# A change to a kernel

A Trainium2 kernel in Tile. Each change is traced through the code before it is run; then its result is given, and at the end why.

## The inputs

The reference program's inputs, by name, type and shape:

~~~text
x: float32 [3327, 256]
adj: float32 [3327, 3327]
L0_gnn_W: float32 [256, 256]
L0_gnn_b: float32 [256]
L1_gnn_W_proj: float32 [256, 256]
L1_gnn_b_proj: float32 [256]
L1_gnn_W_gcn: float32 [256, 256]
L1_gnn_b_gcn: float32 [256]
L2_gnn_W: float32 [256, 256]
L3_gnn_W1: float32 [64, 256]
L3_gnn_W2: float32 [64, 64]
L3_gnn_W3: float32 [64, 256]
L3_gnn_U1: float32 [2, 256, 256]
L3_gnn_U2: float32 [2, 256, 256]
L3_gnn_ln_g: float32 [256]
L3_gnn_ln_b: float32 [256]
~~~

## The kernel

This version passes the check below. Parts that the changes do not touch are left out, as marked.

~~~python
# ... lines 1 to 3 stand in the diff
from concourse import mybir
from concourse.masks import make_identity
from concourse._compat import with_exitstack
F32 = mybir.dt.float32
I32 = mybir.dt.int32
I16 = mybir.dt.int16
U8 = mybir.dt.uint8
BF16 = mybir.dt.bfloat16
AF = mybir.ActivationFunctionType
ALU = mybir.AluOpType
AX = mybir.AxisListType
PSUM = bass.MemoryType.PSUM
N = 3327
D = 256
DA = 64
P = 128
T = 26
NP = T * P
LAST = N - (T - 1) * P
NC = D // P
TOPK = 700
TOP_P = 0.9
# ... lines 26 to 31 stand in the diff
    tc: tile.TileContext,
    x: bass.AP,
    adj: bass.AP,
    adj_t: bass.AP,
    w0t: bass.AP,
    b0: bass.AP,
    wp: bass.AP,
    bp: bass.AP,
    wg: bass.AP,
    bg: bass.AP,
    w2t: bass.AP,
    a1t: bass.AP,
    a2t: bass.AP,
    a3t: bass.AP,
    u1t: bass.AP,
    u2t: bass.AP,
    ln_g: bass.AP,
    ln_b: bass.AP,
    out: bass.AP,
):
# ... lines 52 to 66 stand in the diff
    def transposed(src, pool, name, relu=False):
        pt = ps_tr.tile([P, 4, P], F32, tag="tr", name=f"pt_{name}")
        for c in range(NC):
            nc.tensor.transpose(pt[:, c, :], src[:, c * P : (c + 1) * P], ident)
        dst = pool.tile([P, NC, P], F32, tag="xT", name=f"xT_{name}")
        nc.scalar.activation(dst, pt[:, :NC, :], AF.Relu if relu else AF.Copy)
        return dst
    def search(es, t_bits, top_bit, measure, target, pool, name):
        n = len(es)
        for b in range(top_bit, -1, -1):
            cand = pool.tile([P, 2], I32, tag="cand", name=f"cand_{name}_{b}")
            nc.vector.tensor_scalar(cand[:, :n], t_bits[:, :n], 1 << b, None, ALU.bitwise_or)
            got = pool.tile([P, 2], F32, tag="got", name=f"got_{name}_{b}")
            for j, e in enumerate(es):
                measure(e, cand[:, j : j + 1].bitcast(F32), got[:, j : j + 1])
            reached = pool.tile([P, 2], I32, tag="reached", name=f"reached_{name}_{b}")
            nc.vector.tensor_tensor(reached[:, :n], got[:, :n], target[:, :n], ALU.is_ge)
            nc.vector.scalar_tensor_tensor(
                t_bits[:, :n], reached[:, :n], b, t_bits[:, :n],
                ALU.logical_shift_left, ALU.bitwise_or,
            )
    def keep_first(e, t, n_tied, eq, rank):
# ... lines 89 to 114 stand in the diff
        wpool = lctx.enter_context(tc.tile_pool(name="wpool", bufs=1))
        slabs = lctx.enter_context(tc.tile_pool(name="slabs", bufs=3))
        work = lctx.enter_context(tc.tile_pool(name="work", bufs=3))
        small = lctx.enter_context(tc.tile_pool(name="small", bufs=4))
        xs = xp.tile([P, T, D], F32, name="xs")
        nc.gpsimd.memset(xs[:, T - 1, :], 0.0)
        half = (T - 1) // 2
        for a, b in ((0, half), (half, T - 1)):
            nc.sync.dma_start(
                xs[:, a:b, :], x[a * P : b * P, :].rearrange("(t p) d -> p t d", p=P)
            )
        nc.sync.dma_start(xs[:LAST, T - 1, :], x[(T - 1) * P :, :])
        def weight(src, name):
            w = wpool.tile([P, NC, D], F32, name=name)
            nc.scalar.dma_start(w, src.rearrange("(c p) e -> p c e", p=P))
            return w
        def row(src, pool, name):
            r = pool.tile([P, D], F32, name=name)
            nc.scalar.dma_start(r, src.partition_broadcast(P))
            return r
        w0s, wps, wgs, w2s = (weight(w, n) for w, n in ((w0t, "w0s"), (wp, "wps"), (wg, "wgs"), (w2t, "w2s")))
        b0s, bps, bgs = (row(b, wpool, n) for b, n in ((b0, "b0s"), (bp, "bps"), (bg, "bgs")))
        counts = xp.tile([P, T], F32, name="counts")
        def load_slab(m, name):
            s = slabs.tile([P, T, P], F32, tag="slab", name=f"slab_{name}_{m}")
            nc.sync.dma_start(s, adj_t[m])
            return s
        def slab_times(s, rhs, width, name):
            acc = ps_acc.tile([P, 512], F32, tag="acc", name=f"acc_{name}")
            for k in range(T):
                nc.tensor.matmul(
                    acc[:, :width], s[:, k, :], rhs[:, k, :width], start=(k == 0), stop=(k == T - 1)
                )
            return acc
        mv = [xp.tile([P, T, 2], F32, name=f"mv{i}") for i in range(4)]
        rstd = [xp.tile([P, T], F32, name=f"rstd{i}") for i in range(4)]
        def row_stats(layer, m):
            st = small.tile([P, 6], F32, tag="st", name=f"st_{layer}_{m}")
            nc.vector.bn_stats(st, xs[:, m, :])
            nc.vector.bn_aggr(mv[layer][:, m, :], st)
        def finish_stats(layer):
            r = rstd[layer]
            nc.vector.tensor_scalar(r, mv[layer][:, :, 1], EPS, None, ALU.add)
            nc.scalar.activation(r, r, AF.Sqrt)
            nc.vector.reciprocal(r, r)
        def normalised(layer, m, dst):
            nc.vector.tensor_scalar(
                dst, xs[:, m, :], mv[layer][:, m, 0:1], rstd[layer][:, m : m + 1],
                ALU.subtract, ALU.mult,
            )
        def normed_T(layer, m):
            xn = work.tile([P, D], F32, tag="xn", name=f"xn_{layer}_{m}")
            normalised(layer, m, xn)
            return transposed(xn, work, f"{layer}_{m}", relu=True)
        def project(hT, w, name):
            acc = ps_acc.tile([P, 512], F32, tag="acc", name=f"prj_{name}")
            for c in range(NC):
                nc.tensor.matmul(acc[:, :D], hT[:, c, :], w[:, c, :], start=(c == 0), stop=(c == NC - 1))
            return acc[:, :D]
        for m in range(T):
            row_stats(0, m)
        finish_stats(0)
        rhs0 = xp.tile([P, T, D + 1], F32, tag="rhs", name="rhs0")
        nc.gpsimd.memset(rhs0[:, :, D : D + 1], 1.0)
        for m in range(T):
            pr = project(normed_T(0, m), w0s, f"0_{m}")
            nc.vector.tensor_tensor(rhs0[:, m, :D], pr, b0s, ALU.add)
        for m in range(T):
            s = load_slab(m, "0")
            acc = slab_times(s, rhs0, D + 1, f"l0_{m}")
            pos = work.tile([P, T, P], BF16, tag="pos", name=f"pos_{m}", bufs=2)
# ... lines 186 to 194 stand in the diff
        finish_stats(1)
        nc.vector.reciprocal(rinv, rs)
        nc.scalar.activation(dinv, rs, AF.Sqrt)
# ... lines 198 to 207 stand in the diff
        for m in range(T):
            pr = project(normed_T(1, m), wps, f"1_{m}")
            h2 = work.tile([P, D], F32, tag="h2", name=f"h2_{m}")
            nc.vector.tensor_tensor(h2, pr, bps, ALU.add)
            nc.scalar.activation(h2, h2, AF.Tanh)
            pr2 = project(transposed(h2, work, f"h2_{m}"), wgs, f"1g_{m}")
            nc.vector.tensor_copy(rhs1[:, m, :D], pr2)
        def finish1(m, acc):
            y = work.tile([P, D], F32, tag="y", name=f"y1_{m}")
            nc.vector.tensor_tensor(y, acc[:, :D], bgs, ALU.add)
            nc.vector.scalar_tensor_tensor(xs[:, m, :], y, 0.0, xs[:, m, :], ALU.max, ALU.add)
        def filtered(a):
            nc.vector.scalar_tensor_tensor(a, a, 0.0, a, ALU.max, ALU.mult)
            nc.scalar.activation(a, a, AF.Tanh)
        most_v = nc.values_load(flag[0:1, 0:1])
        with tc.If(most_v > TOPK) as cmp:
            with tc.tile_pool(name="tk", bufs=2) as tk, tc.tile_pool(name="tk1", bufs=1) as tk1:
                junk = tk1.tile([P, NP], U8, name="tk_junk")
                eq = tk1.tile([P, NP], U8, name="tk_eq")
                rank = tk1.tile([P, NP], I16, name="tk_rank")
                k_all = tk1.tile([P, 2], F32, name="k_all")
                nc.vector.memset(k_all, float(TOPK))
                def count(e, t, c):
                    nc.vector.tensor_scalar(junk, e, t, None, ALU.is_ge, ALU.add, accum_out=c)
                for m in range(T):
                    n = P if m < T - 1 else LAST
                    e = tk.tile([P, NP], F32, tag="tk_e", name=f"tk_e_{m}")
                    if n < P:
                        nc.gpsimd.memset(e, 0.0)
                    else:
                        nc.gpsimd.memset(e[:, N:], 0.0)
                    nc.sync.dma_start(e[:n, :N], adj[m * P : m * P + n, :])
                    filtered(e)
                    t_bits = tk.tile([P, 2], I32, tag="tk_t", name=f"tk_t_{m}")
                    nc.vector.memset(t_bits, 0)
                    search([e], t_bits, 29, count, k_all, small, f"tk_{m}")
                    t = t_bits[:, 0:1].bitcast(F32)
                    nc.vector.tensor_scalar(eq, e, t, None, ALU.is_equal)
                    above = small.tile([P, 1], F32, tag="above", name=f"tk_above_{m}")
                    nc.vector.tensor_scalar(junk, e, t, None, ALU.is_gt, ALU.add, accum_out=above)
                    nc.vector.scalar_tensor_tensor(e, e, t, e, ALU.is_gt, ALU.mult)
# ... lines 249 to 255 stand in the diff
                filtered(s.rearrange("p k m -> p (k m)"))
                finish1(m, slab_times(s, rhs1, D, f"l1_{m}"))
        for m in range(T):
            row_stats(2, m)
        finish_stats(2)
        rhs2 = xp.tile([P, T, D + 1], F32, tag="rhs", name="rhs2")
        for m in range(T):
            pr = project(normed_T(2, m), w2s, f"2_{m}")
            nc.vector.tensor_scalar(rhs2[:, m, :D], pr, dinv[:, m : m + 1], None, ALU.mult)
        for m in range(T):
            s = load_slab(m, "2")
            acc = slab_times(s, rhs2, D, f"l2_{m}")
            y = work.tile([P, D], F32, tag="y", name=f"y2_{m}")
            nc.vector.tensor_tensor(y, acc[:, :D], rhs2[:, m, :D], ALU.add)
            nc.vector.tensor_scalar(y, y, dinv[:, m : m + 1], 0.0, ALU.mult, ALU.max)
            nc.vector.tensor_tensor(xs[:, m, :], xs[:, m, :], y, ALU.add)
# ... lines 272 to 451 stand in the diff
    import concourse.tile as _tile
    from concourse import mybir as _mybir
    from concourse.bass_utils import run_bass_kernel_spmd as _run
    a = {k: _np.asarray(v) for k, v in inputs.items()}
    padded = _np.zeros((NP, NP), a["adj"].dtype)
    padded[:N, :N] = a["adj"]
    given = {
        "x": a["x"],
        "adj": a["adj"],
        "adj_t": padded.reshape(T, P, T, P).transpose(0, 3, 2, 1),
        "w0t": a["L0_gnn_W"].T,
        "b0": a["L0_gnn_b"],
        "wp": a["L1_gnn_W_proj"],
        "bp": a["L1_gnn_b_proj"],
        "wg": a["L1_gnn_W_gcn"],
        "bg": a["L1_gnn_b_gcn"],
        "w2t": a["L2_gnn_W"].T,
        "a1t": a["L3_gnn_W1"].T,
        "a2t": a["L3_gnn_W2"].T,
        "a3t": a["L3_gnn_W3"].T,
        "u1t": a["L3_gnn_U1"].transpose(0, 2, 1),
        "u2t": a["L3_gnn_U2"].transpose(0, 2, 1),
# ... lines 474 to 478 left out
    for name, v in given.items():
        v = _np.ascontiguousarray(v)
        arrays[f"in_{name}_dram"] = v
        args.append(
            nc.dram_tensor(f"in_{name}_dram", v.shape, _mybir.dt.from_np(v.dtype), kind="ExternalInput").ap()
        )
    args.append(nc.dram_tensor("out_0_dram", (N, D), _mybir.dt.float32, kind="ExternalOutput").ap())
# ... lines 486 to 489 left out
~~~

## The check

Each version is built for the chip and then run in the instruction-level simulator with its race detector on. The run must end, and the outputs must be finite and agree with the reference within bounds. A version can fail by a data race, a semaphore race, a deadlock, NaN or inf, wrong values, a read of memory that it has not written, or a refusal by the build. The simulator fills memory that was never written with NaN and refuses most reads of bytes that still belong to an earlier tile. Tile gives a tile its slot at its first write; tiles of one tag take their slots in the order in which the code first writes them, while other ready work may be reordered; a deadlock over slots is found when the kernel is built.

## Change 1, to the kernel above

~~~diff
--- before.py
+++ after.py
@@ -1,3 +1,4 @@
+import math
 from contextlib import ExitStack
 import concourse.bass as bass
 import concourse.tile as tile
@@ -26,6 +27,11 @@
 EPS = 1e-5
 LOW = 12
 HIGH = T - LOW
+Z90 = 1.2815516
+PDF90 = 0.1754983
+AIM = 20.0
+ROUNDS = 5
+ROUNDING = 4e-6
 @with_exitstack
 def kernel_body(
     ctx: ExitStack,
@@ -52,15 +58,17 @@
     nc = tc.nc
     const = ctx.enter_context(tc.tile_pool(name="const", bufs=1))
     ps_tr = ctx.enter_context(tc.tile_pool(name="ps_tr", bufs=2, space=PSUM))
-    ps_acc = ctx.enter_context(tc.tile_pool(name="ps_acc", bufs=3, space=PSUM))
-    ps_row = ctx.enter_context(tc.tile_pool(name="ps_row", bufs=3, space=PSUM))
+    ps_acc = ctx.enter_context(tc.tile_pool(name="ps_acc", bufs=2, space=PSUM))
+    ps_row = ctx.enter_context(tc.tile_pool(name="ps_row", bufs=2, space=PSUM))
     dram = ctx.enter_context(tc.tile_pool(name="dram", bufs=1, space=bass.MemoryType.DRAM))
     ident = const.tile([P, P], F32, name="ident")
     make_identity(nc, ident)
     ones = const.tile([P, 1], F32, name="ones")
     nc.gpsimd.memset(ones, 1.0)
     x3_dram = dram.tile([P, T, D], F32, name="x3_dram")
-    h3 = const.tile([P, T, D + 1], F32, name="h3")
+    z_dram = dram.tile([P, T, D], F32, name="z_dram")
+    hT_dram = dram.tile([P, T, NC, P], F32, name="hT_dram")
+    h3 = const.tile([P, T, D], F32, name="h3")
     rs = const.tile([P, T], F32, name="rs")
     rinv = const.tile([P, T], F32, name="rinv")
     dinv = const.tile([P, T], F32, name="dinv")
@@ -89,26 +97,31 @@
         nc.vector.tensor_tensor_scan(rank, eq, eq, 0.0, ALU.add, ALU.max)
         nc.vector.scalar_tensor_tensor(eq, rank, n_tied, eq, ALU.is_lt, ALU.mult)
         nc.vector.scalar_tensor_tensor(e, eq, t, e, ALU.mult, ALU.add)
-    def rows_times(e, rhs, width, pool, name):
-        acc = ps_acc.tile([P, 512], F32, tag="acc", name=f"acc_{name}")
-        groups = [range(g, min(g + 4, T)) for g in range(0, T, 4)]
+    GROUPS = [range(g, min(g + 4, T)) for g in range(0, T, 4)]
+    def rows_times_steps(acc, e, rhs, pool, name):
+        width = rhs.shape[2]
         def turn(g):
             pt = ps_tr.tile([P, 4, P], F32, tag="tr", name=f"pt_{name}_{g}")
-            blocks = groups[g]
+            blocks = GROUPS[g]
             for j, k in enumerate(blocks):
                 nc.tensor.transpose(pt[:, j, :], e[:, k * P : (k + 1) * P], ident)
-            eT = pool.tile([P, 4, P], F32, tag="eT", name=f"eT_{name}_{g}")
-            nc.scalar.copy(eT[:, : len(blocks), :], pt[:, : len(blocks), :])
+            eT = pool.tile([P, 4, P], F32, tag="eT", name=f"eT_{name}_{g}", bufs=3)
+            with tc.high_priority():
+                nc.scalar.copy(eT[:, : len(blocks), :], pt[:, : len(blocks), :])
             return eT
-        nxt = turn(0)
-        for g, blocks in enumerate(groups):
-            eT = nxt
-            if g + 1 < len(groups):
-                nxt = turn(g + 1)
+        ready = [turn(0), turn(1)]
+        for g, blocks in enumerate(GROUPS):
+            if g + 2 < len(GROUPS):
+                ready.append(turn(g + 2))
             for j, k in enumerate(blocks):
                 nc.tensor.matmul(
-                    acc[:, :width], eT[:, j, :], rhs[:, k, :width], start=(k == 0), stop=(k == T - 1)
+                    acc[:, :width], ready[g][:, j, :], rhs[:, k, :], start=(k == 0), stop=(k == T - 1)
                 )
+            yield g
+    def rows_times(e, rhs, pool, name):
+        acc = ps_acc.tile([P, 512], F32, tag="acc", name=f"acc_{name}")
+        for _ in rows_times_steps(acc, e, rhs, pool, name):
+            pass
         return acc
     with ExitStack() as lctx:
         xp = lctx.enter_context(tc.tile_pool(name="xp", bufs=1))
@@ -186,9 +199,9 @@
             nc.vector.tensor_scalar(pos, s, 0.0, None, ALU.is_gt)
             part = work.tile([P, P], F32, tag="part", name=f"part_{m}")
             nc.vector.tensor_reduce(part, pos.rearrange("p k m -> p m k"), AX.X, ALU.add)
-            pc = ps_row.tile([P, 512], F32, tag="row", name=f"pc_{m}")
-            nc.tensor.matmul(pc[:, :1], part, ones, start=True, stop=True)
-            nc.vector.tensor_copy(counts[:, m : m + 1], pc[:, :1])
+            pc = ps_row.tile([P, 2, 512], F32, tag="row", name=f"pc_{m}")
+            nc.tensor.matmul(pc[:, 0, :1], part, ones, start=True, stop=True)
+            nc.vector.tensor_copy(counts[:, m : m + 1], pc[:, 0, :1])
             nc.vector.tensor_tensor(xs[:, m, :], xs[:, m, :], acc[:, :D], ALU.add)
             nc.vector.tensor_scalar(rs[:, m : m + 1], acc[:, D : D + 1], 1.0, None, ALU.add)
             row_stats(1, m)
@@ -198,10 +211,10 @@
         nc.vector.reciprocal(dinv, dinv)
         most = small.tile([P, 1], F32, name="most")
         nc.vector.tensor_reduce(most, counts, AX.X, ALU.max)
-        pm = ps_row.tile([P, 512], F32, tag="row", name="pm")
-        nc.tensor.transpose(pm[:1, :P], most, ident)
+        pm = ps_row.tile([P, 2, 512], F32, tag="row", name="pm")
+        nc.tensor.transpose(pm[:1, 0, :P], most, ident)
         most1 = small.tile([1, 1], F32, name="most1")
-        nc.vector.tensor_reduce(most1, pm[:1, :P], AX.X, ALU.max)
+        nc.vector.tensor_reduce(most1, pm[:1, 0, :P], AX.X, ALU.max)
         flag = xp.tile([1, 1], I32, name="flag")
         nc.vector.tensor_copy(flag, most1)
         rhs1 = xp.tile([P, T, D + 1], F32, tag="rhs", name="rhs1")
@@ -249,7 +262,7 @@
                     tied = small.tile([P, 1], F32, tag="tied", name=f"tk_tied_{m}")
                     nc.vector.tensor_scalar(tied, above, -1.0, TOPK + 1.0, ALU.mult, ALU.add)
                     keep_first(e, t, tied, eq, rank)
-                    finish1(m, rows_times(e, rhs1, D, work, f"tk_{m}"))
+                    finish1(m, rows_times(e, rhs1[:, :, :D], work, f"tk_{m}"))
         with cmp.Else():
             for m in range(T):
                 s = load_slab(m, "1")
@@ -272,180 +285,455 @@
             nc.scalar.dma_start(x3_dram[:, m, :], xs[:, m, :])
             row_stats(3, m)
         finish_stats(3)
-        nc.gpsimd.memset(h3[:, :, D : D + 1], 1.0)
-        for m in range(T):
-            normalised(3, m, h3[:, m, :D])
-            nc.vector.tensor_scalar(h3[:, m, :D], h3[:, m, :D], 0.0, None, ALU.max)
+        for m in range(T):
+            normalised(3, m, h3[:, m, :])
+            nc.vector.tensor_scalar(h3[:, m, :], h3[:, m, :], 0.0, None, ALU.max)
+    def only_exp_and_ln():
+        tc.keep_in_program_order(nc.scalar.preload_act_table_set("natural_log_exp_and_others"))
+    only_exp_and_ln()
     big = ctx.enter_context(tc.tile_pool(name="big", bufs=1))
     keys = ctx.enter_context(tc.tile_pool(name="keys", bufs=2))
     ep = ctx.enter_context(tc.tile_pool(name="ep", bufs=3))
-    slabs3 = ctx.enter_context(tc.tile_pool(name="slabs3", bufs=2))
-    w3 = ctx.enter_context(tc.tile_pool(name="w3", bufs=3))
+    slabs3 = ctx.enter_context(tc.tile_pool(name="slabs3", bufs=3))
+    w3 = ctx.enter_context(tc.tile_pool(name="w3", bufs=2))
     sm3 = ctx.enter_context(tc.tile_pool(name="sm3", bufs=4))
-    xf1 = big.tile([P, T, D], F32, name="xf1")
-    xa1 = big.tile([P, T, D + 1], F32, name="xa1")
-    nc.gpsimd.memset(xa1[:, :, D : D + 1], 1.0)
-    junk = big.tile([P, NP], U8, name="junk")
-    eq = big.tile([P, NP], U8, name="eq")
-    rank = big.tile([P, NP], I16, name="rank")
-    a1s = big.tile([P, NC, DA], F32, name="a1s")
+    fs = big.tile([P, T, D], F32, name="fs")
+    vs = big.tile([P, T, D], F32, name="vs")
+    qT = big.tile([P, T * P], F32, name="qT")
+    QUARTERS = (0, 7, 14, 20, 26)
+    w = big.tile([P, 7 * P], F32, name="w")
+    junk = w.bitcast(U8)[:, :NP]
+    junk_a = big.tile([P, NP], U8, name="junk_a")
+    def column(value, name):
+        c = big.tile([P, 1], F32, name=name)
+        nc.gpsimd.memset(c, value)
+        return c
+    tiny = column(1e-5, "tiny")
+    ln_z = column(math.log(Z90), "ln_z")
+    a1s = sm3.tile([P, NC, DA], F32, name="a1s", bufs=1)
     nc.scalar.dma_start(a1s, a1t.rearrange("(c p) e -> p c e", p=P))
-    a2s = big.tile([DA, 2, DA], F32, name="a2s")
+    a2s = sm3.tile([DA, DA], F32, name="a2s", bufs=1)
+    nc.scalar.dma_start(a2s, a2t)
     a3s = big.tile([P, NC, 2, DA], F32, name="a3s")
     for i in range(2):
-        nc.scalar.dma_start(a2s[:, i, :], a2t)
         nc.scalar.dma_start(a3s[:, :, i, :], a3t.rearrange("(c p) e -> p c e", p=P))
     u1s = big.tile([P, 2, NC, D], F32, name="u1s")
     nc.scalar.dma_start(u1s, u1t.rearrange("s (c p) e -> p s c e", p=P))
-    u2s = big.tile([P, 2, NC, D], F32, name="u2s")
-    nc.scalar.dma_start(u2s, u2t.rearrange("s (c p) e -> p s c e", p=P))
+    u2s = big.tile([P, NC, 2, D], F32, name="u2s")
+    for i in range(2):
+        nc.scalar.dma_start(u2s[:, :, i, :], u2t[i].rearrange("(c p) e -> p c e", p=P))
     gs = big.tile([P, D], F32, name="gs")
     nc.scalar.dma_start(gs, ln_g.partition_broadcast(P))
     bs = big.tile([P, D], F32, name="bs")
     nc.scalar.dma_start(bs, ln_b.partition_broadcast(P))
-    def add_keys(kT, xT, m):
-        pk = ps_acc.tile([P, 512], F32, tag="acc", name=f"pk_{kT.name}_{m}")
+    a12s = big.tile([P, NC, 2, DA], F32, name="a12s")
+    pw = ps_tr.tile([P, 4, P], F32, tag="tr", name="pt_w1")
+    for c in range(NC):
+        nc.tensor.transpose(pw[:DA, c, :], a1s[:, c, :], ident)
+    w1s = w3.tile([DA, NC, P], F32, tag="xT", name="w1s")
+    nc.scalar.copy(w1s, pw[:DA, :NC, :])
+    p12 = ps_acc.tile([P, 512], F32, tag="acc", name="p12")
+    for c in range(NC):
+        nc.tensor.matmul(p12[:, c * DA : (c + 1) * DA], w1s[:, c, :], a2s, start=True, stop=True)
+    for i in range(2):
+        nc.scalar.copy(a12s[:, :, i, :], p12[:, : NC * DA].rearrange("p (c e) -> p c e", c=NC))
+    halves = big.tile([P, P], F32, name="halves")
+    for i in range(2):
+        nc.vector.tensor_tensor(
+            halves[:, i * DA : (i + 1) * DA], ident[:, :DA], ident[:, DA:], ALU.add
+        )
+    ones_sq = big.tile([P, P], F32, name="ones_sq")
+    nc.gpsimd.memset(ones_sq, 1.0)
+    real = big.tile([P, 1], F32, name="real")
+    nc.vector.tensor_scalar(real, ident[:, LAST : LAST + 1], -1.0, 1.0, ALU.mult, ALU.add)
+    def add_node(kT, ksum, xT, m, name):
+        acc = ps_acc.tile([P, 512], F32, tag="acc", name=f"pkq_{name}")
+        for i, w12 in enumerate((a3s, a12s)):
+            for c in range(NC):
+                nc.tensor.matmul(
+                    acc[:, i * P : (i + 1) * P], w12[:, c].rearrange("p i e -> p (i e)"), xT[:, c, :],
+                    start=(c == 0), stop=(c == NC - 1),
+                )
+        r, col = (0, m) if m < LOW else (DA, m - LOW)
+        n = P if m < T - 1 else LAST
+        with tc.high_priority():
+            nc.scalar.activation(
+                kT[r : r + DA, col * P : col * P + n], acc[r : r + DA, :n], AF.Copy,
+                accum_out=ksum[r : r + DA, m : m + 1],
+            )
+            nc.scalar.copy(qT[:, m * P : (m + 1) * P], acc[:, P : 2 * P])
+    def new_keys(name):
+        kT = keys.tile([P, HIGH * P], F32, tag="kT", name=f"kT_{name}")
+        ksum = keys.tile([P, T], F32, tag="ksum", name=f"ksum_{name}")
+        nc.gpsimd.memset(ksum, 0.0)
+        return kT, ksum
+    def centre(kT, ksum, name):
+        total = sm3.tile([P, 1], F32, tag="ktotal", name=f"ktotal_{name}")
+        nc.vector.tensor_reduce(total, ksum, AX.X, ALU.add)
+        pk = ps_acc.tile([P, 512], F32, tag="acc", name=f"pk_mean_{name}")
+        nc.tensor.matmul(pk[:, :1], halves, total, start=True, stop=True)
+        mean = sm3.tile([P, 1], F32, tag="kmean", name=f"kmean_{name}")
+        nc.vector.tensor_scalar(mean, pk[:, :1], -1.0 / N, None, ALU.mult)
+        for r, n in ((0, LOW * P), (DA, N - LOW * P)):
+            k = kT[r : r + DA, :n]
+            nc.vector.tensor_scalar(k, k, mean[r : r + DA, :], None, ALU.add)
+    def query(xT, dst, name):
+        pq = ps_acc.tile([P, 512], F32, tag="acc", name=f"pq_{name}")
         for c in range(NC):
             nc.tensor.matmul(
-                pk[:, :P], a3s[:, c].rearrange("p i e -> p (i e)"), xT[:, c, :],
+                pq[:, :P], a12s[:, c].rearrange("p i e -> p (i e)"), xT[:, c, :],
                 start=(c == 0), stop=(c == NC - 1),
             )
-        r, col = (0, m) if m < LOW else (DA, m - LOW)
-        nc.scalar.copy(kT[r : r + DA, col * P : (col + 1) * P], pk[r : r + DA, :P])
-    def queries(xT, name):
-        p1 = ps_acc.tile([P, 512], F32, tag="acc", name=f"p1_{name}")
-        for c in range(NC):
-            nc.tensor.matmul(p1[:DA, :P], a1s[:, c, :], xT[:, c, :], start=(c == 0), stop=(c == NC - 1))
-        q1 = w3.tile([DA, P], F32, tag="q1", name=f"q1_{name}")
-        nc.scalar.copy(q1, p1[:DA, :P])
-        p2 = ps_acc.tile([P, 512], F32, tag="acc", name=f"p2_{name}")
-        nc.tensor.matmul(p2[:, :P], a2s.rearrange("p i e -> p (i e)"), q1, start=True, stop=True)
-        qT = w3.tile([P, P], F32, tag="qT", name=f"qT_{name}")
-        nc.scalar.copy(qT, p2[:, :P])
-        return qT
-    def scores(step, m, xa, kT, target):
+        nc.scalar.copy(dst, pq[:, :P])
+    CHUNKS = (NP - 256) // 1024
+    def logits_steps(kT, q, e, name, evict):
+        main = e[:, : CHUNKS * 1024].rearrange("p (h c n) -> p h c n", h=2, n=512)
+        for c in range(CHUNKS + 1):
+            pl = ps_row.tile([P, 2, 512], F32, tag="row", name=f"pl_{name}_{c}")
+            if c < CHUNKS:
+                for h in range(2):
+                    nc.tensor.matmul(
+                        pl[:, h, :], q[h * DA : (h + 1) * DA, :],
+                        kT[h * DA : (h + 1) * DA, c * 512 : (c + 1) * 512],
+                        start=True, stop=True,
+                    )
+                evict(c, main[:, :, c, :], pl)
+                yield c
+            else:
+                n = N - CHUNKS * 1024
+                nc.tensor.matmul(
+                    pl[:, 0, :n], q[DA:, :], kT[DA:, c * 512 : c * 512 + n], start=True, stop=True
+                )
+                evict(c, e[:, CHUNKS * 1024 : N], pl[:, 0, :n])
+                yield c
+    def scores(step, m, kT):
         name = f"{step}_{m}"
-        xT = transposed(xa[:, m, :], w3, f"q_{name}")
-        qT = queries(xT, name)
         e = ep.tile([P, NP], F32, tag="e", name=f"e_{name}")
         nc.gpsimd.memset(e[:, N:], 0.0)
-        for r, first, end in ((0, 0, LOW * P), (DA, LOW * P, N)):
-            for n0 in range(first, end, 512):
-                w = min(512, end - n0)
-                pl = ps_row.tile([P, 512], F32, tag="row", name=f"pl_{name}_{n0}")
+        parts = sm3.tile([P, CHUNKS + 1], F32, tag="parts", name=f"parts_{name}")
+        def evict(c, dst, src):
+            nc.scalar.activation(dst, src, AF.Exp, accum_out=parts[:, c : c + 1])
+        return e, parts, logits_steps(kT, qT[:, m * P : (m + 1) * P], e, name, evict)
+    def search_fast(step, m, e, parts, st):
+        name = f"{step}_{m}"
+        def s(tag, width=1):
+            bufs = (6 if tag == "den" else 2) if width < 32 else 1
+            return sm3.tile([P, width], F32, tag=tag, name=f"{tag}_{name}", bufs=bufs)
+        total, mean, lnv, c, t = s("total"), s("mean"), s("lnv"), s("c"), s("t")
+        nc.vector.tensor_reduce(total, parts, AX.X, ALU.add)
+        nc.scalar.activation(mean, total, AF.Ln, scale=1.0 / N)
+        nc.scalar.activation(lnv, mean, AF.Ln, bias=tiny, scale=2.0)
+        nc.scalar.activation(c, lnv, AF.Exp, bias=ln_z, scale=0.5)
+        nc.vector.scalar_tensor_tensor(t, mean, 2.0, c, ALU.mult, ALU.subtract)
+        nc.scalar.activation(t, t, AF.Exp)
+        target = st["target"][:, m : m + 1]
+        nc.vector.tensor_scalar(target, total, TOP_P, None, ALU.mult)
+        rest, rate = s("rest"), s("rate")
+        nc.vector.tensor_tensor(rest, total, target, ALU.subtract)
+        nc.vector.reciprocal(rate, total)
+        nc.vector.scalar_tensor_tensor(rate, rate, -1.0 / (PDF90 * Z90), c, ALU.mult, ALU.mult)
+        short, sign, u, t1 = s("short"), s("sign"), s("u0"), s("t1")
+        nc.scalar.activation(junk_a, e, AF.Relu, scale=-1.0, bias=t, accum_out=short)
+        nc.scalar.activation(junk_a, e, AF.Sign, scale=-1.0, bias=t, accum_out=sign)
+        nc.vector.tensor_scalar(u, sign, 0.5, NP / 2 - AIM, ALU.mult, ALU.add)
+        nc.vector.scalar_tensor_tensor(u, u, t, short, ALU.mult, ALU.subtract)
+        nc.vector.tensor_scalar(u, u, rest, t, ALU.subtract, ALU.mult)
+        nc.vector.scalar_tensor_tensor(t1, u, rate, t, ALU.mult, ALU.add)
+        t = t1
+        got, u, t2 = s("got"), s("u1"), s("t2")
+        nc.vector.scalar_tensor_tensor(junk, e, t, e, ALU.is_lt, ALU.mult, accum_out=got)
+        nc.vector.scalar_tensor_tensor(u, t, -AIM, got, ALU.mult, ALU.add)
+        nc.vector.tensor_scalar(u, u, rest, t, ALU.subtract, ALU.mult)
+        nc.vector.scalar_tensor_tensor(t2, u, rate, t, ALU.mult, ALU.add)
+        t = t2
+        below, first, cand = s("below", 4), s("first"), s("cand", 8 * T)
+        for g in range(4):
+            a, b = QUARTERS[g : g + 2]
+            eg = e[:, a * P : b * P]
+            nc.vector.scalar_tensor_tensor(
+                w[:, : (b - a) * P], eg, t, eg, ALU.is_lt, ALU.mult, accum_out=below[:, g : g + 1]
+            )
+            for k in range(a, b):
+                nc.vector.max(cand[:, 8 * k : 8 * k + 8], w[:, (k - a) * P : (k - a + 1) * P])
+        nc.vector.tensor_reduce(first, below, AX.X, ALU.add)
+        nc.vector.tensor_tensor(first, total, first, ALU.subtract)
+        v = s("v", 8 * ROUNDS)
+        for k in range(ROUNDS):
+            nc.vector.max(v[:, 8 * k : 8 * k + 8], cand)
+            if k + 1 < ROUNDS:
+                left = s(f"cand{k % 2}", 8 * T)
+                nc.vector.match_replace(left, v[:, 8 * k : 8 * k + 8], cand, 0.0)
+                cand = left
+        cum, out = s("cum", 8 * ROUNDS), s("out", 8 * ROUNDS)
+        nc.vector.tensor_tensor_scan(cum, v, v, first, ALU.add, ALU.max)
+        nc.vector.scalar_tensor_tensor(out, cum, target, v, ALU.subtract, ALU.is_ge)
+        nc.vector.scalar_tensor_tensor(out, out, t, v, ALU.mult, ALU.max)
+        least = st["least"][:, m : m + 1]
+        nc.vector.tensor_reduce(least, out, AX.X, ALU.min)
+        nc.vector.scalar_tensor_tensor(
+            e, e, least, e, ALU.is_ge, ALU.mult, accum_out=st["kept"][:, m : m + 1]
+        )
+        den = s("den")
+        nc.vector.reciprocal(den, st["kept"][:, m : m + 1])
+        return den
+    def new_state(step):
+        return {
+            k: sm3.tile([P, T], F32, tag=f"all_{k}", name=f"all_{k}_{step}", bufs=1)
+            for k in ("target", "least", "kept")
+        }
+    def failed(step, st):
+        ok, x = (
+            sm3.tile([P, T], F32, tag=f"{t}_all", name=f"{t}_{step}", bufs=1) for t in ("ok", "x")
+        )
+        nc.vector.scalar_tensor_tensor(
+            ok, st["target"], 1.0 - ROUNDING, st["kept"], ALU.mult, ALU.is_le
+        )
+        nc.vector.tensor_tensor(x, st["kept"], st["least"], ALU.subtract)
+        nc.vector.scalar_tensor_tensor(x, st["target"], 1.0 + ROUNDING, x, ALU.mult, ALU.is_gt)
+        nc.vector.tensor_tensor(ok, ok, x, ALU.mult)
+        nc.vector.tensor_scalar(ok, ok, -1.0, 1.0, ALU.mult, ALU.add)
+        nc.vector.tensor_tensor(ok[:, T - 1 :], ok[:, T - 1 :], real, ALU.mult)
+        pf = ps_acc.tile([P, 512], F32, tag="acc", name=f"pf_{step}")
+        nc.tensor.matmul(pf[:, :T], ones_sq, ok, start=True, stop=True)
+        flags = sm3.tile([1, T + 1], I32, tag="flags", name=f"flags_{step}", bufs=1)
+        nc.vector.tensor_copy(flags[:, :T], pf[:1, :T])
+        most3 = sm3.tile([1, 1], F32, tag="most3", name=f"most3_{step}")
+        nc.vector.tensor_reduce(most3, pf[:1, :T], AX.X, ALU.max)
+        nc.vector.tensor_copy(flags[:, T:], most3)
+        return flags
+    def propagated_steps(acc, step, m, xf):
+        h = T // 2
+        for g in range(2):
+            s = slabs3.tile([P, h, P], F32, tag="slab3", name=f"slab3_{step}_{m}_{g}")
+            nc.sync.dma_start(s, adj_t[m, :, g * h : (g + 1) * h, :])
+            if m // h == g:
+                nc.gpsimd.tensor_tensor(s[:, m - g * h, :], s[:, m - g * h, :], ident, ALU.add)
+            for j in range(h):
+                k = g * h + j
+                nc.tensor.matmul(acc[:, :D], s[:, j, :], xf[:, k, :], start=(k == 0), stop=(k == T - 1))
+                yield k
+    def new_acc(name):
+        return ps_acc.tile([P, 512], F32, tag="acc", name=name)
+    def run(steps, at=None):
+        for k in steps:
+            for what in (at or {}).get(k, ()):
+                what()
+    class AttentionOfFirstStep:
+        def __init__(self, m, acc, den, name):
+            self.m, self.name = m, name
+            self.xa = w3.tile([P, D], F32, tag="xa", name=f"xa_{name}")
+            with tc.high_priority():
+                nc.scalar.activation(self.xa, acc[:, :D], AF.Copy, scale=den)
+        def turn(self):
+            with tc.high_priority():
+                self.xT = transposed(self.xa, w3, f"a_{self.name}")
+        def node(self):
+            add_node(kT1, ksum1, self.xT, self.m, f"1_{self.name}")
+        def values(self):
+            m = self.m
+            acc = new_acc(f"u2_{self.name}")
+            for c in range(NC):
                 nc.tensor.matmul(
-                    pl[:, :w], qT[r : r + DA, :], kT[r : r + DA, n0 - first : n0 - first + w],
-                    start=True, stop=True,
+                    acc, self.xT[:, c, :], u2s[:, c].rearrange("p s e -> p (s e)"),
+                    start=(c == 0), stop=(c == NC - 1),
                 )
-                nc.scalar.copy(e[:, n0 : n0 + w], pl[:, :w])
-        top = sm3.tile([P, 1], F32, tag="top", name=f"top_{name}")
+            z = w3.tile([P, D], F32, tag="z", name=f"z0_{self.name}")
+            with tc.high_priority():
+                nc.scalar.copy(vs[:, m, :], acc[:, D:])
+                nc.vector.tensor_tensor(z, acc[:, :D], h3[:, m, :], ALU.add)
+            nc.sync.dma_start(z_dram[:, m, :], z)
+    class PropagationOfFirstStep:
+        def __init__(self, m, acc):
+            self.m = m
+            self.xf = w3.tile([P, D], F32, tag="xf", name=f"xf_{m}")
+            with tc.high_priority():
+                nc.scalar.activation(self.xf, acc[:, :D], AF.Copy, scale=rinv[:, m : m + 1])
+            self.hT = w3.tile([P, NC, P], F32, tag="hT", name=f"hT_{m}")
+            nc.sync.dma_start(self.hT, hT_dram[:, m])
+        def turn(self):
+            with tc.high_priority():
+                self.xT = transposed(self.xf, w3, f"f_{self.m}")
+        def sums(self):
+            acc = new_acc(f"u1_{self.m}")
+            parts = [(xT[:, c, :], u1s[:, s, c, :]) for s, xT in enumerate((self.hT, self.xT)) for c in range(NC)]
+            for i, (xT, u) in enumerate(parts):
+                nc.tensor.matmul(acc[:, :D], xT, u, start=(i == 0), stop=(i == len(parts) - 1))
+            with tc.high_priority():
+                nc.scalar.copy(fs[:, self.m, :], acc[:, :D])
+    def finish3(m, y, acc, name):
+        z = w3.tile([P, D], F32, tag="z", name=f"z1_{name}")
+        nc.sync.dma_start(z, z_dram[:, m, :])
+        x3 = w3.tile([P, D], F32, tag="xf", name=f"x3_{name}")
+        nc.sync.dma_start(x3, x3_dram[:, m, :])
+        nc.gpsimd.tensor_tensor(z, z, y, ALU.add)
+        with tc.high_priority():
+            nc.vector.scalar_tensor_tensor(z, acc[:, :D], rinv[:, m : m + 1], z, ALU.mult, ALU.add)
+        st = sm3.tile([P, 6], F32, tag="st3", name=f"st3_{name}")
+        nc.vector.bn_stats(st, z)
+        mv3 = sm3.tile([P, 2], F32, tag="mv3", name=f"mv3_{name}")
+        nc.vector.bn_aggr(mv3, st)
+        r, y = (sm3.tile([P, 1], F32, tag=t, name=f"{t}_{name}") for t in ("r3", "rr3"))
+        nc.vector.tensor_scalar(r, mv3[:, 1:2], EPS, -0.5, ALU.add, ALU.pow)
+        nc.vector.tensor_scalar(y, mv3[:, 1:2], EPS, r, ALU.add, ALU.mult)
+        nc.vector.scalar_tensor_tensor(y, y, -0.5, r, ALU.mult, ALU.mult)
+        nc.vector.scalar_tensor_tensor(r, y, 1.5, r, ALU.add, ALU.mult)
+        nc.vector.tensor_scalar(z, z, mv3[:, 0:1], r, ALU.subtract, ALU.mult)
+        nc.gpsimd.tensor_tensor(z, z, gs, ALU.mult)
+        nc.gpsimd.tensor_tensor(z, z, bs, ALU.add)
+        nc.gpsimd.tensor_tensor(z, z, x3, ALU.add)
+        n = P if m < T - 1 else LAST
+        nc.sync.dma_start(out[m * P : m * P + n, :], z[:n, :])
+    def attention_of_second_step(m, acc, den, name):
+        y = w3.tile([P, D], F32, tag="xa", name=f"y_{name}")
+        with tc.high_priority():
+            nc.scalar.activation(y, acc[:, :D], AF.Copy, scale=den)
+        return y
+    def mass(e, t, s):
+        nc.vector.scalar_tensor_tensor(junk, e, t, e, ALU.is_ge, ALU.mult, accum_out=s)
+    def general(step, m, kT, gen):
+        name = f"g_{step}_{m}"
+        if step == 0:
+            q = w3.tile([P, NC, P], F32, tag="hT", name=f"q_{name}")[:, 0, :]
+            query(transposed(h3[:, m, :], w3, f"q_{name}"), q, name)
+        else:
+            q = qT[:, m * P : (m + 1) * P]
+        e = ep.tile([P, NP], F32, tag="e", name=f"e_{name}")
+        nc.gpsimd.memset(e[:, N:], 0.0)
+        run(logits_steps(kT, q, e, name, lambda c, dst, src: nc.scalar.copy(dst, src)))
+        def s(tag, width=1, dtype=F32):
+            return gen.tile([P, width], dtype, tag=tag, name=f"{tag}_{name}")
+        top, total, target = s("top"), s("gtotal"), s("gtarget", 2)
         nc.vector.tensor_reduce(top, e[:, :N], AX.X, ALU.max)
         nc.vector.tensor_scalar(top, top, -1.0, 0.5, ALU.mult, ALU.add)
-        total = sm3.tile([P, 1], F32, tag="total", name=f"total_{name}")
         nc.scalar.activation(e[:, :N], e[:, :N], AF.Exp, bias=top, accum_out=total)
-        nc.vector.tensor_scalar(target, total, TOP_P, None, ALU.mult)
-        return e, xT
-    def mass(e, t, s):
-        nc.vector.scalar_tensor_tensor(junk, e, t, e, ALU.is_ge, ALU.mult, accum_out=s)
-    def nucleus(e, t, target, name):
-        above = sm3.tile([P, 1], F32, tag="above3", name=f"above_{name}")
-        tied = sm3.tile([P, 1], F32, tag="tied3", name=f"tied_{name}")
+        nc.vector.tensor_scalar(target[:, 0:1], total, TOP_P, None, ALU.mult)
+        t_bits = s("t_bits", 2, I32)
+        nc.vector.memset(t_bits, 0x38000000)
+        search([e], t_bits, 26, mass, target, gen, name)
+        t = t_bits[:, 0:1].bitcast(F32)
+        above, tied = s("above3"), s("tied3")
+        rank, eq = (
+            slabs3.tile([P, T // 2, P], F32, tag="slab3", name=f"{t}_{name}").rearrange("p k m -> p (k m)")
+            for t in ("rank", "eq")
+        )
+        rank, eq = rank.bitcast(I16), eq.bitcast(U8)[:, :NP]
         nc.vector.tensor_scalar(eq, e, t, None, ALU.is_equal)
         nc.vector.scalar_tensor_tensor(e, e, t, e, ALU.is_gt, ALU.mult, accum_out=above)
         nc.vector.reciprocal(tied, t)
-        nc.vector.tensor_tensor(above, target, above, ALU.subtract)
+        nc.vector.tensor_tensor(above, target[:, 0:1], above, ALU.subtract)
         nc.vector.tensor_tensor(tied, above, tied, ALU.mult)
         nc.vector.tensor_scalar(tied, tied, 0.5, 1.0, ALU.max, ALU.add)
         keep_first(e, t, tied, eq, rank)
-    def propagated(step, m, xf):
-        acc = ps_acc.tile([P, 512], F32, tag="acc", name=f"xf_{step}_{m}")
-        nc.tensor.matmul(acc[:, :D], ident, xf[:, m, :D], start=True, stop=False)
-        for g in range(2):
-            h = T // 2
-            s = slabs3.tile([P, h, P], F32, tag="slab3", name=f"slab3_{step}_{m}_{g}")
-            nc.sync.dma_start(s, adj_t[m, :, g * h : (g + 1) * h, :])
-            for j in range(h):
-                k = g * h + j
-                nc.tensor.matmul(acc[:, :D], s[:, j, :], xf[:, k, :D], start=False, stop=(k == T - 1))
-        return acc
-    def finish3(m, xaT1, xf2, xa2):
-        parts = [
-            (xaT1, u2s[:, 0]),
-            (transposed(xf1[:, m, :], w3, f"f1_{m}"), u1s[:, 0]),
-            (transposed(xf2, w3, f"f2_{m}"), u1s[:, 1]),
-            (transposed(xa2, w3, f"a2_{m}"), u2s[:, 1]),
-        ]
-        acc = ps_acc.tile([P, 512], F32, tag="acc", name=f"z_{m}")
-        nc.tensor.matmul(acc[:, :D], ident, h3[:, m, :D], start=True, stop=False)
-        for i, (xT, u) in enumerate(parts):
-            for c in range(NC):
-                nc.tensor.matmul(
-                    acc[:, :D], xT[:, c, :], u[:, c, :], start=False, stop=(i == 3 and c == NC - 1)
-                )
-        x3 = w3.tile([P, D], F32, tag="x3", name=f"x3_{m}")
-        nc.sync.dma_start(x3, x3_dram[:, m, :])
-        st = sm3.tile([P, 6], F32, tag="st3", name=f"st3_{m}")
-        nc.vector.bn_stats(st, acc[:, :D])
-        mv3 = sm3.tile([P, 2], F32, tag="mv3", name=f"mv3_{m}")
-        nc.vector.bn_aggr(mv3, st)
-        sd = sm3.tile([P, 1], F32, tag="sd", name=f"sd_{m}")
-        nc.vector.tensor_scalar(sd, mv3[:, 1:2], EPS, None, ALU.add)
-        nc.scalar.activation(sd, sd, AF.Sqrt)
-        nc.vector.reciprocal(sd, sd)
-        y = w3.tile([P, D], F32, tag="y3", name=f"y3_{m}")
-        nc.vector.tensor_scalar(y, acc[:, :D], mv3[:, 0:1], sd, ALU.subtract, ALU.mult)
-        nc.gpsimd.tensor_tensor(y, y, gs, ALU.mult)
-        nc.gpsimd.tensor_tensor(y, y, bs, ALU.add)
-        nc.gpsimd.tensor_tensor(y, y, x3, ALU.add)
-        n = P if m < T - 1 else LAST
-        nc.sync.dma_start(out[m * P : m * P + n, :], y[:n, :])
-    kT = keys.tile([P, HIGH * P], F32, tag="kT", name="kT_0")
-    for m in range(T):
-        add_keys(kT, transposed(h3[:, m, :], w3, f"k_0_{m}"), m)
-    def scores_for(step, m, xa, kT, targets):
-        p, j = divmod(m, 2)
-        if j == 0:
-            targets[p] = sm3.tile([P, 2], F32, tag="target", name=f"target_{step}_{p}")
-        return scores(step, m, xa, kT, targets[p][:, j : j + 1])
-    for step in range(2):
-        xf, xa = (h3, h3) if step == 0 else (xf1, xa1)
-        if step == 0:
-            kT_next = keys.tile([P, HIGH * P], F32, tag="kT", name="kT_1")
-        targets = {}
-        made = {m: scores_for(step, m, xa, kT, targets) for m in range(2)}
-        for p in range(T // 2):
-            pair = (2 * p, 2 * p + 1)
-            t_bits = sm3.tile([P, 2], I32, tag="t_bits", name=f"t_{step}_{p}")
-            nc.vector.memset(t_bits, 0x38000000)
-            search([made[m][0] for m in pair], t_bits, 26, mass, targets[p], sm3, f"{step}_{p}")
-            new_f = {}
-            for m in pair:
-                acc = propagated(step, m, xf)
-                new_f[m] = xf1[:, m, :] if step == 0 else w3.tile(
-                    [P, D], F32, tag="xf2", name=f"xf2_{m}"
-                )
-                nc.scalar.activation(new_f[m], acc[:, :D], AF.Copy, scale=rinv[:, m : m + 1])
-            for j, m in enumerate(pair):
-                if m + 2 < T:
-                    ahead = m + 2
-                    if j == 0:
-                        made[ahead] = scores_for(step, ahead, xa, kT, targets)
-                e, xT = made.pop(m)
-                nucleus(e, t_bits[:, j : j + 1].bitcast(F32), targets[p][:, j : j + 1], f"{step}_{m}")
-                acc = rows_times(e, xa, D + 1, w3, f"a_{step}_{m}")
-                if j == 1 and m + 2 < T:
-                    made[ahead] = scores_for(step, ahead, xa, kT, targets)
-                den = sm3.tile([P, 1], F32, tag="den", name=f"den_{step}_{m}")
-                nc.vector.reciprocal(den, acc[:, D : D + 1])
-                if step == 0:
-                    nc.scalar.activation(xa1[:, m, :D], acc[:, :D], AF.Copy, scale=den)
-                    add_keys(kT_next, transposed(xa1[:, m, :], w3, f"k_1_{m}"), m)
-                else:
-                    xa2 = w3.tile([P, D], F32, tag="xa2", name=f"xa2_{m}")
-                    nc.scalar.activation(xa2, acc[:, :D], AF.Copy, scale=den)
-                    finish3(m, xT, new_f[m], xa2)
-        if step == 0:
-            kT = kT_next
+        kept, den = s("gkept"), s("gden")
+        nc.scalar.activation(junk_a, e, AF.Copy, accum_out=kept)
+        nc.vector.reciprocal(den, kept)
+        return e, den
+    def if_failed(step, flags, body):
+        n_failed = nc.values_load(flags[0:1, T : T + 1])
+        with tc.If(n_failed > 0):
+            with tc.tile_pool(name=f"gen{step}", bufs=1) as gen:
+                for m in range(T):
+                    n_here = nc.values_load(flags[0:1, m : m + 1])
+                    with tc.If(n_here > 0):
+                        body(m, gen)
+    kT0, ksum0 = new_keys("0")
+    kT1, ksum1 = new_keys("1")
+    AHEAD = 3
+    LATE = 3
+    in_order = {mybir.EngineType.PE}
+    with tc.manual_schedule(engines=in_order):
+        turned = {}
+        def turn_h(m):
+            turned[m] = transposed(h3[:, m, :], w3, f"k_0_{m}")
+            nc.sync.dma_start(hT_dram[:, m], turned[m])
+        turn_h(0)
+        for m in range(T):
+            if m + 1 < T:
+                turn_h(m + 1)
+            add_node(kT0, ksum0, turned.pop(m), m, f"0_{m}")
+        centre(kT0, ksum0, "0")
+        st0, made, dens, props = new_state("0"), {}, {}, []
+        def prepare(step, m, kT):
+            made[m] = scores(step, m, kT)
+            return made[m][2]
+        def find(step, m, st):
+            dens[m] = search_fast(step, m, *made[m][:2], st)
+        def propagate_first(m, at):
+            acc = new_acc(f"f0_{m}")
+            run(propagated_steps(acc, 0, m, h3), at)
+            props.append(PropagationOfFirstStep(m, acc))
+        def spread(steps, first=3, gap=5):
+            return {first + gap * i: [lambda: next(steps, None)] for i in range(CHUNKS + 1)}
+        def merged(*plans):
+            out = {}
+            for p in plans:
+                for k, v in p.items():
+                    out.setdefault(k, []).extend(v)
+            return out
+        run(prepare(0, 0, kT0))
+        find(0, 0, st0)
+        for m in range(2):
+            propagate_first(m, spread(prepare(0, m + 1, kT0)))
+            find(0, m + 1, st0)
+        for m in range(T):
+            acc = new_acc(f"a0_{m}")
+            plan = {}
+            if props:
+                p = props.pop(0)
+                plan = {2: [p.turn], 4: [p.sums]}
+            run(rows_times_steps(acc, made.pop(m)[0], h3, w3, f"a0_{m}"), plan)
+            a = AttentionOfFirstStep(m, acc, dens.pop(m), f"{m}")
+            after = {11: [a.turn], 17: [a.node], 24: [a.values]}
+            steps = prepare(0, m + AHEAD, kT0) if m + AHEAD < T else iter(())
+            if m + 2 < T - LATE:
+                propagate_first(m + 2, merged(spread(steps), after))
+            else:
+                run(steps)
+                for k in after:
+                    after[k][0]()
+            if m + AHEAD < T:
+                find(0, m + AHEAD, st0)
+        flags0 = failed("0", st0)
+        propagate_first(T - LATE, {})
+    def redo_first(m, gen):
+        e, den = general(0, m, kT0, gen)
+        a = AttentionOfFirstStep(m, rows_times(e, h3, w3, f"ga0_{m}"), den, f"g{m}")
+        a.turn()
+        a.node()
+        a.values()
+    if_failed(0, flags0, redo_first)
+    only_exp_and_ln()
+    with tc.manual_schedule(engines=in_order):
+        centre(kT1, ksum1, "1")
+        st1 = new_state("1")
+        run(prepare(1, 0, kT1))
+        find(1, 0, st1)
+        for i in range(1, LATE):
+            plan = spread(prepare(1, i, kT1))
+            p = props.pop(0)
+            propagate_first(T - LATE + i, merged(plan, {2: [p.turn], 10: [p.sums]}))
+            find(1, i, st1)
+        p = props.pop(0)
+        p.turn()
+        p.sums()
+        def propagate_second(m, at):
+            acc = new_acc(f"f1_{m}")
+            run(propagated_steps(acc, 1, m, fs), at)
+            return acc
+        for m in range(T):
+            acc = new_acc(f"a1_{m}")
+            run(rows_times_steps(acc, made.pop(m)[0], vs, w3, f"a1_{m}"))
+            y = attention_of_second_step(m, acc, dens.pop(m), f"{m}")
+            plan = spread(prepare(1, m + AHEAD, kT1)) if m + AHEAD < T else {}
+            finish3(m, y, propagate_second(m, plan), f"{m}")
+            if m + AHEAD < T:
+                find(1, m + AHEAD, st1)
+        flags1 = failed("1", st1)
+    def redo_second(m, gen):
+        e, den = general(1, m, kT1, gen)
+        y = attention_of_second_step(m, rows_times(e, vs, w3, f"ga1_{m}"), den, f"g{m}")
+        finish3(m, y, propagate_second(m, {}), f"g{m}")
+    if_failed(1, flags1, redo_second)
 def kernel(**inputs):
     import numpy as _np
     import concourse.bacc as _bacc
~~~

### Trace

**1. Hunks.**
- Adds `math` and five constants.
- `ps_acc` and `ps_row` go from 3 to 2 bufs. `z_dram` and `hT_dram` are new. `h3` loses its ones column.
- `rows_times` becomes a generator, with tag `eT` at 3 bufs and two turns ahead.
- `pc` and `pm` become `[P,2,512]`, written in bank 0.
- The top-k call passes `rhs1[:, :, :D]`.
- Layer 3 is rewritten: `fs`, `vs`, `qT`, centred keys, `search_fast`, `failed`, fallback `If`s and a manual PE order.

**2. PSUM banks.** `tr` takes 2×1, `acc` 2×1 and `row` 2×2, so 8 of 8.
- The matmuls with `h=0` and `h=1` use row tiles 0 and 64. The Trainium skill, "PSUM — Partial Sum Buffer", forbids two row tiles in one bank at once. They write `pl[:, 0, :]` and `pl[:, 1, :]`, which are separate banks.
- In `add_node`, group `i=0` (c=0,1) ends before `i=1` starts. The second start clears bits, not data.
- Each `p12` matmul is start and stop, so nothing accumulates there.

**3. SBUF bytes, 32-byte padding.**
- `const`: 512+32+26624+3×128 = 27552.
- `big`: 53248+13312+3584+3328+1024+8192+2048+1024+1024+96 = 86880.
- `keys` 14592, `ep` 39936, `slabs3` 19968.
- `w3`: five tags × 2048, plus `eT` 6144 = 16384.
- `sm3`: `a1s`, `a2s` 768; `ktotal`, `kmean`, `parts` 384; sixteen narrow tags × 64 = 1024; `den` 192; three `cand` tags 2496; `v`, `cum`, `out` 480; five `[P,T]` tiles 640; `flags`, `most3` 256; four finish tags 512. Sum 6752.
- `gen`: 11×32 = 352.
- Total 212416 against about 208 KiB, which is about 212,800 bytes. It fits with about 400 bytes to spare.

**4. Are unwritten keys read?** `CHUNKS` = 3072//1024 = 3.
- Rows 0:64 are written for m=0..11, columns 0..1535, and read at `c*512`, c≤2.
- Rows 64:128 are written up to 13·128+127 = 1791. The tail reads 1536:1536+255 = 1791, and `centre` uses `N - LOW*P` = 1791. Column 1791 is never touched.
- In `e`, `h=0` covers 0..1535, `h=1` covers 1536..3071, the tail 3072..3326, and the memset 3327.
- The unused half of each `ksum` column is zeroed by `memset(ksum, 0.0)`.
- Bitcasts: `w` gives 3584 bytes ≥ 3328. A slab tile gives 6656 bytes, which is 3328 `I16` values.

**5. Slots, step 0.**
- `eT`: turns 0, 1, 2 fill three slots. Turn 3 follows group 0's matmuls on PE, and those free a slot.
- `acc`: `a0_m` is open while `u1` takes the other slot at g=4. `f0` is open while `pkq` (k=17) and then `u2` (k=24) take the other in turn. Never three.
- `e`: 0, 1, 2 are live, and `e_3` is first written after `rows_times_steps` has consumed `e_0`.
- `xf` and `hT` (2 bufs): props 0 and 1 are live; prop 2 is made after `p.turn` and `p.sums` of prop 0.
- `spread` fires at k = 3, 8, 13, 18, four times, matching `CHUNKS + 1`.
- `cand0` and `cand1` alternate at one buf each, and each new one reads the other tag.

No cycle forms.

**6. Loop ends.**
- `m + 2 < 23` holds up to m=20, so props 0..22 are made and popped at m=0..22. For m=21 and 22, `run(steps)` produces the scores.
- Prop 23 is made before the `If` and holds one `hT` slot. The fallback `q` takes the other.
- i=1 sums prop 23, i=2 sums prop 24, and the last pop sums prop 25. All of `fs` is written before `propagate_second`, and all of `vs` by `values`.
- `qT[:, m]` is overwritten by `a.node` at trip m. Its step-0 read was traced three trips earlier, or in the prologue. The fallback for step 0 recomputes `q` through `query`.
- `centre(kT1, ...)` stands after `if_failed(0, ...)`, so redone keys are centred too.

**7. Algebra.**
- `p12[p,f]` = Σe W1[e,p]·W2[f,e], the two old query stages in one.
- `halves` adds partitions j and j+64. Subtracting the key mean shifts each logit row by a constant, which `den` cancels.
- Old: z = h3 + xa1·U2₀ + xf1·U1₀ + xf2·U1₁ + xa2·U2₁.
- New: `z` = h3 + xa1·U2₀; `y` is attention over `vs` = xa1·U2₁; and `fs` = h3·U1₀ + xf1·U1₁, propagated and scaled by `rinv`, gives the other two terms.
- The self loop moves to `s[:, m - g*h, :] + ident`. For m=13, g=1 and index 0, so k=13.
- In `finish3`, `y` is rebound only after `tensor_tensor(z, z, y, ...)`. The step r·(1.5 − 0.5·v·r²) is the right refinement.

**8. Search.**
- The flag `cum - target >= v` marks elements whose preceding mass already reaches the target. These map to `t`, the others to `v`, and the minimum is the crossing value.
- A bad `t`, a missed candidate or a tie breaks `kept ≥ target` or `kept − least < target`, and `failed` sends that block to `general`.
- Can `kept` be 0? If nothing reaches `t`, `first` is about 0, the first flag is false, and `least` ≤ the largest element.
- Can the second `Ln` see a negative value? Centred logits make total/N ≥ 1, and `tiny` = 1e-5 covers rounding.
- Padded row with equal logits: `t` runs 0.99596, 0.99786, 0.99976, `v` = 0, `least` = `t`, `kept` = total. This is finite, and `real` masks partition 127.
- `Exp` now runs without the row maximum. Overflow needs centred logits near 88, and the printed lines give no data range.

**9. Operands.**
- GpSimd touches only SBUF tiles (`s`, `z`, `y`, `x3` among them).
- Each VectorE instruction has at most one PSUM input.
- The pointer `mean[r : r + DA]` starts on the same partition as `k`.
- The `Exp` evict reads two banks, which the Trainium skill, "Advanced Engine Details and Errata", allows on trn2.
- `junk_a` is `U8`, but the Trainium skill, "ScalarE activation tables", says the accumulator adds the fp32 results, so `short` and `sign` keep their values.
- On `ALU.pow` on VectorE, on the table preload and on registers for 27 `values_load` per fallback, the Trainium skill does not say. These stay open.

**10. Ordering.** `z_dram` and `hT_dram` are pool tiles, so Tile orders each load after its store. The second write of `out` lies inside an `If`, which is scheduled as a unit apart from the main loop. No explicit wait was removed.

**11. Weighing.** No printed line forces a fault. The riskiest new access is the tail read `kT[DA:, c*512 : c*512 + n]`. It is closed by `n = N - CHUNKS * 1024`, which ends exactly at the last written column. What remains is a possible refusal (`pow`, about 400 bytes of SBUF margin, registers), then a fault in the fallback path. The version should pass.

Verdict before the run: it passes the check (chance of passing: 62 in 100).

### Result

The version deadlocked.

~~~text
DeadlockException: Deadlock detected!
Tile q_g_0_0_19222 (needed by I-19210, BassTileConditionalBlock from kernel.py::633) is waiting for a slot of tag 'hT' of pool 'w3' (bufs=2); only 1 of that tag's slots is held (by hT_23_19200), but this control-flow block can't start until as many are free as its body uses.
If the tiles on a line above must be live at the same time, raise bufs= for their tag or give some of them another tag.
  line 774, in kernel: with _tile.TileContext(nc) as tc:
~~~

## Trying a fix

The message says that the conditional block cannot start: its body, first at `q_g_0_0`, uses tag `hT` of pool `w3`, and `hT_23` holds one of the two slots. `propagate_first(T - LATE, {})` makes prop 23 before `if_failed(0, ...)`, and `self.hT` is last read by its `sums`, at i=1 after the block. The body is one unit that asks for two free slots, likely because `q` is made once per m. So the block waits for a tile that only later code releases. Step 6 counted one slot for each. The change set this off by giving `q` tag `hT`. The repair here keeps `q` off that tag. `qT[:, m * P : (m + 1) * P]` is usable without any slot: the redone block rewrites it in `a.node()` after its logits. `xf_23` is also held, but `redo_first` uses no `xf`; nothing printed is held over the second block in a tag it uses.

~~~diff
--- before.py
+++ after.py
@@ -593,9 +593,7 @@
     def general(step, m, kT, gen):
         name = f"g_{step}_{m}"
+        q = qT[:, m * P : (m + 1) * P]
         if step == 0:
-            q = w3.tile([P, NC, P], F32, tag="hT", name=f"q_{name}")[:, 0, :]
             query(transposed(h3[:, m, :], w3, f"q_{name}"), q, name)
-        else:
-            q = qT[:, m * P : (m + 1) * P]
         e = ep.tile([P, NP], F32, tag="e", name=f"e_{name}")
         nc.gpsimd.memset(e[:, N:], 0.0)
~~~

The first fallback no longer uses tag `hT`, so `hT_23` may stay live across it. No SBUF is added. The new use of `qT` is bounded: `query` writes block m, the logits read it, and `a.node()` replaces it with the second-step query before the block ends; blocks that are not redone stay untouched. What remains is a fault that the deadlock hid: another slot wait, `ALU.pow`, or values in the simulator. Chance of passing: 75 in 100.

The patched version was refused by the build.

~~~text
DOES NOT COMPILE: (TensorScalarPtr: I-28746)Source Kernel "kernel:"File "kernel.py",line 576 [INTERNAL_ERROR] [NCC_IXCG864] ISA check failed
 6# 0x00005631CC71A59B in bin/walrus_driver
[cut]
~~~

### A second try, on top of the first

The run shows that the first fault is gone: no slot wait is reported. The build now refuses a `TensorScalarPtr` at `kernel.py` line 576, error NCC_IXCG864, the ISA check; the output is cut. The first message put the conditional block at line 633. Taken as `with tc.If(n_failed > 0):`, which recounting upwards from `def kernel` at line 737 confirms, `def finish3` is line 563 and line 576 its fourteenth: `ALU.add, ALU.pow` with `EPS` and -0.5. `pow` is the only operation there that no other printed line uses, so it is likely what is refused. The repair can supply (variance + EPS)^-0.5 without `pow` and without leaving the preloaded Exp and Ln set: Exp(-0.5 · Ln(variance + tiny)), where `tiny` is 1e-5, as `EPS` is. The lines below it refine `r` and stay. No other printed line uses `pow`.

~~~diff
--- before.py
+++ after.py
@@ -574,5 +574,6 @@
         nc.vector.bn_aggr(mv3, st)
         r, y = (sm3.tile([P, 1], F32, tag=t, name=f"{t}_{name}") for t in ("r3", "rr3"))
-        nc.vector.tensor_scalar(r, mv3[:, 1:2], EPS, -0.5, ALU.add, ALU.pow)
+        nc.scalar.activation(r, mv3[:, 1:2], AF.Ln, bias=tiny)
+        nc.scalar.activation(r, r, AF.Exp, scale=-0.5)
         nc.vector.tensor_scalar(y, mv3[:, 1:2], EPS, r, ALU.add, ALU.mult)
         nc.vector.scalar_tensor_tensor(y, y, -0.5, r, ALU.mult, ALU.mult)
~~~

Both functions are already used in `search_fast`, with `tiny` as a bias, so the build has met these forms. The argument of Ln is at least about 1e-5, and the Newton step that follows removes most of the table error of Exp. No tile is added, so slots and SBUF stay as they were. The risk left is another instruction that the build refuses after line 576, or a race or wrong value in the simulator, which has reported nothing yet. Chance of passing: 77 in 100.

The patched version passed the check.

The run confirms both repairs: one removed the slot wait, and the next passed with `pow` gone. It does not isolate `pow` by an experiment of its own, and the patched version was not run on a chip. The patch cures both faults. It gives up only the single VectorE `pow` instruction. Loading `hT_23` after the block should also have removed the slot wait; that was not run. The forecast's "with `tiny` as a bias" holds for Ln; in `search_fast`, Exp takes `ln_z` or no bias.

## Why change 1 failed

The slot rule comes from the message: this conditional block cannot start until as many slots of tag `hT` are free as its body uses. In the original kernel the queries had their own tag `qT` and stood in no `If`, so nothing held across a block could stop them.

The second fault has its own rule: an instruction must pass the build's ISA check, whatever its tiles and slots. The original `finish3` added `EPS` on VectorE, took the root with `AF.Sqrt` on ScalarE and inverted it with `reciprocal`. The change put `ALU.pow` in place of that root and inverse. The build named that line, and passed once Ln and Exp stood there.

On a chip. The build stops while the instructions are being ordered, so no program exists and nothing reaches a chip.

The trace in hindsight. Step 6 stood on the first fault and closed it wrongly: "Prop 23 is made before the `If` and holds one `hT` slot. The fallback `q` takes the other." It counted tiles live at one moment, as in straight code, and assumed that a conditional block can start with one free slot. Step 5's "No cycle forms" holds for the loop that it traces, not for the `If` that follows it. Step 10 called the `If` a unit but applied that only to `out`. "No printed line forces a fault" in step 11 is therefore false.

Step 9 left `ALU.pow` open and step 11 named it as a possible refusal, which the second run bore out; the deadlock had hidden it. The bank count and the total of 212416 bytes recount correctly, and the patched version adds no tile. Step 8 assumed equal logits for the padded row without checking: `finish1` adds `max(acc + bgs, 0)` to that row, so it need not be zero.

To carry over. When a change leaves a tile written before a `tc.If` and last used after it, list the tags that the body of the block allocates, over all its loop trips, and check that the held tile's tag is not among them unless enough slots stay free for the whole body. Treat an operation that no passing line uses as a separate risk of refusal, which an earlier build error can hide.
